# A change to a kernel

A Trainium2 kernel in Tile for eight cores. Each change is traced through the code before it is run; then its result is given, and at the end why.

## The inputs

From the reference program:

~~~python
kernel_name = 'mk_seq_preln_d1_jaxref_r4_edf942'
_drawn_inputs = setup_float32
def setup_float32(seed: int=0):
    np.random.seed(seed)
    _w = jnp.asarray
    def _L0_attn_setup():
        import jax, jax.numpy as jnp
        import numpy as np
        import math
        B, S, D = (8, 512, 256)
        def _trunc_normal(key, shape, fan_in, fan_out):
            std = math.sqrt(2.0 / (fan_in + fan_out))
            return jax.random.truncated_normal(key, -3.0, 3.0, shape, jnp.float32) * std
        key = jax.random.key(0)
        kx, kq, kk, kv, ko = jax.random.split(key, 5)
        return {'in_features': jax.random.normal(kx, (B, S, D), jnp.float32), 'Wq': _trunc_normal(kq, (D, D), D, D), 'Wk': _trunc_normal(kk, (D, D), D, D), 'Wv': _trunc_normal(kv, (D, D), D, D), 'Wo': _trunc_normal(ko, (D, D), D, D)}
    _L0_attn_in = _L0_attn_setup()
    def _L0_ffn_setup():
        import jax, jax.numpy as jnp
        import numpy as np
        E = 8
        D = 256
        H = 512
        TOP_K = 2
        key = jax.random.key(0)
        k_x, k_g, k_w1, k_w2 = jax.random.split(key, 4)
        B, S = (4, 512)
        inp = {'input': jax.random.normal(k_x, (B, S, D), dtype=jnp.float32), 'Wg': jax.random.normal(k_g, (D, E), dtype=jnp.float32) * 0.02, 'W1': jax.random.normal(k_w1, (E, D, H), dtype=jnp.float32) * 0.02, 'b1': jnp.zeros((E, H), dtype=jnp.float32), 'W2': jax.random.normal(k_w2, (E, H, D), dtype=jnp.float32) * 0.02, 'b2': jnp.zeros((E, D), dtype=jnp.float32)}
        return inp
    _L0_ffn_in = _L0_ffn_setup()
    _d = {'L0_attn_in_features': _L0_attn_in['in_features'], 'L0_attn_Wq': _L0_attn_in['Wq'], 'L0_attn_Wk': _L0_attn_in['Wk'], 'L0_attn_Wv': _L0_attn_in['Wv'], 'L0_attn_Wo': _L0_attn_in['Wo'], 'L0_ffn_Wg': _L0_ffn_in['Wg'], 'L0_ffn_W1': _L0_ffn_in['W1'], 'L0_ffn_b1': _L0_ffn_in['b1'], 'L0_ffn_W2': _L0_ffn_in['W2'], 'L0_ffn_b2': _L0_ffn_in['b2']}
    _x0 = _d['L0_attn_in_features']
    _d['L0_attn_in_features'] = jax.random.normal(jax.random.fold_in(jax.random.key(0), 1), (1, 4096, 256), dtype=_x0.dtype)
    del _x0
    return _d
def setup_float32(seed=0):
    import zlib
    import numpy as np
    out = dict(_drawn_inputs(seed))
    spreads = {'L0_ffn_b1': (0.0, 0.365), 'L0_ffn_b2': (0.0, 0.1)}
    factors = {}
    for name, (base, spread) in spreads.items():
        noise = np.random.default_rng([zlib.crc32(name.encode()), seed]).standard_normal(out[name].shape)
        drawn = base * np.exp(spread * noise) if base else spread * noise
        out[name] = jnp.asarray(drawn.astype(out[name].dtype))
    for name, factor in factors.items():
        out[name] = (out[name] * factor).astype(out[name].dtype)
    return out
def setup_inputs():
    return {k: jnp.asarray(v).astype(jnp.bfloat16) for k, v in setup_float32(0).items()}
~~~

## The kernel

This version passes the check below.

~~~python
import contextlib
import ml_dtypes
import numpy as np
import concourse.bass as bass
import concourse.tile as tile
from concourse import bass_isa, mybir
BF = mybir.dt.bfloat16
F32 = mybir.dt.float32
I32 = mybir.dt.int32
U32 = mybir.dt.uint32
ACT = mybir.ActivationFunctionType
ALU = mybir.AluOpType
AX = mybir.AxisListType
EPS = 1e-5
SCALE = 1.0 / 16.0
CAP = 56
BOUND = 70.0
def input_shard_spec():
    return {}
def kernel(tc, ins, outs):
    nc = tc.nc
    x = ins["L0_attn_in_features"][0]
    out = outs[0][0]
    pid = nc.sync.partition_id()
    p = np.arange(128)[:, None]
    mask_np = np.stack([(8 * (p % 16) + p // 16 <= 8 * np.arange(16)[None, :] + c) for c in range(8)])
    mask_tab = nc.inline_tensor(mask_np.astype(ml_dtypes.bfloat16), name="mask_tab")
    cb_np = np.concatenate(
        [
            np.eye(128),
            (p < np.arange(128)[None, :]).astype(np.float64),
            np.broadcast_to(np.arange(1, CAP + 1)[None, :], (128, CAP)),
            np.broadcast_to(np.arange(8)[None, :], (128, 8)),
        ],
        axis=1,
    )
    cb_tab = nc.inline_tensor(cb_np.astype(ml_dtypes.bfloat16), name="cb_tab")
    st = contextlib.ExitStack()
    with st:
        const = st.enter_context(tc.sbuf_pool(name="const", bufs=1))
        work = st.enter_context(tc.sbuf_pool(name="work", bufs=3))
        ptp = st.enter_context(tc.sbuf_pool(name="ptp", bufs=4))
        ps_s = st.enter_context(tc.psum_pool(name="ps_s", bufs=3))
        ps_o = st.enter_context(tc.psum_pool(name="ps_o", bufs=1))
        ps_t = st.enter_context(tc.psum_pool(name="ps_t", bufs=3))
        xq = const.tile([128, 4, 256], BF, name="xq")
        xqv = x.rearrange("(j p c) d -> p j c d", p=128, c=8)
        for js in (slice(0, 1), slice(1, 4)):
            nc.sync.dma_start(out=xq[:, js].unsqueeze(2), in_=xqv[:, js, bass.ds(pid, 1), :])
        EN = mybir.EngineType
        order = tc.manual_schedule(engines={EN.PE, EN.Pool})
        order.__enter__()
        start = tc.manual_schedule(engines={EN.PE, EN.Pool, EN.DVE, EN.Activation})
        start.__enter__()
        epst = const.tile([128, 1], F32, name="epst")
        nc.vector.memset(epst[:], EPS)
        nc.scalar.preload_act_table_set("natural_log_exp_and_others")
        cb = const.tile([128, 128 + 128 + CAP + 8], BF, name="cb")
        nc.scalar.dma_start(out=cb[:], in_=cb_tab[:, :])
        wts = {n: const.tile([128, 2, 256], BF, name=n) for n in ("Wq", "Wk", "Wv", "Wo")}
        def load_w(eng, n):
            eng.dma_start(out=wts[n][:], in_=ins["L0_attn_" + n].rearrange("(t p) d -> p t d", p=128))
        load_w(nc.scalar, "Wq")
        load_w(nc.scalar, "Wk")
        mask = const.tile([128, 16], BF, name="mask")
        nc.sync.dma_start(out=mask[:], in_=mask_tab[bass.ds(pid, 1), :, :].rearrange("o p i -> (o p) i"))
        ident = cb[:, 0:128]
        upper = cb[:, 128:256]
        iota_c = cb[:, 256:256 + CAP]
        iota8 = cb[:, 256 + CAP:264 + CAP]
        wg = const.tile([128, 2, 8], BF, name="wg")
        nc.sync.dma_start(out=wg[:], in_=ins["L0_ffn_Wg"].rearrange("(t p) e -> p t e", p=128))
        b1r = const.tile([32, 128], BF, name="b1r")
        nc.sync.dma_start(out=b1r[:], in_=ins["L0_ffn_b1"].rearrange("e (t p) -> (e t) p", p=128))
        load_w(nc.sync, "Wv")
        load_w(nc.sync, "Wo")
        w1 = const.tile([128, 8, 2, 512], BF, name="w1")
        w2 = const.tile([128, 8, 4, 256], BF, name="w2")
        w1v = ins["L0_ffn_W1"].rearrange("e (t p) h -> p e t h", p=128)
        w2v = ins["L0_ffn_W2"].rearrange("e (t p) d -> p e t d", p=128)
        xnq = [const.tile([128, 256], BF, name="xnq%d" % j) for j in range(4)]
        xnqT = [const.tile([128, 16, 2, 8], BF, name="xnqT%d" % j) for j in range(4)]
        vn = [const.tile([128, 8, 256], BF, name="vn%d" % j) for j in range(4)]
        xnT = [const.tile([128, 8, 256], BF, name="xnT%d" % j) for j in range(4)]
        qT = [const.tile([128, 2, 256], BF, name="qT%d" % h) for h in range(2)]
        res = [const.tile([128, 256], BF, name="res%d" % j) for j in range(4)]
        late = [const.tile([128, 8, 256], BF, name="late%d" % j) for j in range(4)]
        flags = const.tile([1, 8, 8], F32, name="flags")
        every = [const.tile([128, 8, 256], BF, name="every%d" % j) for j in range(4)]
        cc = st.enter_context(tc.collective(replica_groups=[list(range(8))], shared_outs=[v[:] for v in vn + xnT + every + late + [flags]], sems=17))
        def rsqrt(y, v, n):
            ve = work.tile([128, n], F32, name="nv%d" % n)
            nc.scalar.activation(ve[:], v, ACT.Ln, bias=epst[:])
            nc.scalar.activation(y, ve[:], ACT.Exp, scale=-0.5)
        def ln(dst, src, js):
            n = len(js)
            stats = work.tile([128, n, 6], F32, name="stats%d" % n)
            mv = work.tile([128, n, 2], F32, name="mv%d" % n)
            rstd = work.tile([128, n], F32, name="rstd%d" % n)
            for i, j in enumerate(js):
                nc.vector.bn_stats(out=stats[:, i, :], in_=src(j))
                nc.vector.bn_aggr(out=mv[:, i, :], in_=stats[:, i, :])
            rsqrt(rstd[:], mv[:, :, 1], n)
            for i, j in enumerate(js):
                nc.vector.tensor_scalar(out=dst(j), in0=src(j), scalar1=mv[:, i, 0:1], scalar2=rstd[:, i:i + 1], op0=ALU.subtract, op1=ALU.mult)
        warm = const.tile([128, 512], BF, name="warm")
        nc.vector.memset(warm[:], 0.0)
        pw = ps_s.tile([128, 512], F32, name="pw", tag="s")
        def warm_up(n):
            for _ in range(n):
                nc.tensor.matmul(pw[:], lhsT=warm[:, 0:128], rhs=warm[:], start=True, stop=True)
        warm_up(6)
        stats = const.tile([128, 4, 6], F32, name="statsq")
        mv = const.tile([128, 4, 2], F32, name="mvq")
        std = const.tile([128, 4], F32, name="stdq")
        rstd = const.tile([128, 4], F32, name="rstdq")
        M = const.tile([128, 2, 256], BF, name="M")
        def stat(j):
            nc.vector.bn_stats(out=stats[:, j, :], in_=xq[:, j, :])
        def aggr(j):
            nc.vector.bn_aggr(out=mv[:, j, :], in_=stats[:, j, :])
        def root(js):
            nc.scalar.activation(std[:, js], mv[:, js, 1], ACT.Ln, bias=epst[:])
            nc.scalar.activation(rstd[:, js], std[:, js], ACT.Exp, scale=-0.5)
        def norm(j):
            nc.vector.tensor_scalar(out=xnq[j][:], in0=xq[:, j, :], scalar1=mv[:, j, 0:1], scalar2=rstd[:, j:j + 1], op0=ALU.subtract, op1=ALU.mult)
        def turn(j):
            pt = ps_t.tile([128, 2, 128], BF, name="ptq", tag="t")
            for a in range(2):
                nc.tensor.transpose(pt[:, a, :], xnq[j][:, 128 * a:128 * a + 128], ident)
            nc.vector.tensor_copy(xnqT[j][:].rearrange("p b k a -> p k a b"), pt[:].rearrange("p k (a b) -> p k a b", b=16))
            nc.vector.memset(xnq[j][:, 255:256], 1.0)
        def send_keys(j):
            inc = cc.remote_dma_broadcast_einops(xnT[j][:], xnqT[j][:].rearrange("p b k a -> p (b k a)"), remote_sem=cc.sems[j], repeat="R p f -> S p R f")
            cc.wait_inc(cc.sems[j], inc, acquire=[xnT[j][:]])
            inc = cc.remote_dma_broadcast_einops(
                vn[j][:], xnq[j][:], remote_sem=cc.sems[4 + j], repeat="R (a b) d -> S (R b) a d", sizes=dict(a=8, b=16)
            )
            cc.wait_inc(cc.sems[4 + j], inc, acquire=[vn[j][:]])
        def query(j):
            pt = ps_t.tile([128, 2, 128], F32, name="ptq2", tag="t")
            for a in range(2):
                for k in range(2):
                    nc.tensor.matmul(pt[:, a, :], lhsT=M[:, k, 128 * a:128 * a + 128], rhs=xnqT[j][:, :, k, :].rearrange("p b a -> p a b"), start=(k == 0), stop=(k == 1))
            nc.scalar.copy(qT[j // 2][:, :, 128 * (j % 2):128 * (j % 2) + 128], pt[:])
        pm_ = ps_t.tile([128, 2, 256], F32, name="pm_", tag="t")
        for a in range(2):
            for k in range(2):
                nc.tensor.matmul(pm_[:, a, :], lhsT=wts["Wq"][:, k, 128 * a:128 * a + 128], rhs=wts["Wk"][:, k, :], start=(k == 0), stop=(k == 1))
        warm_up(3)
        stat(0)
        aggr(0)
        root(slice(0, 1))
        stat(1)
        aggr(1)
        root(slice(1, 2))
        nc.scalar.copy(M[:], pm_[:])
        for j in (0, 1):
            norm(j)
        for j in (0, 1):
            turn(j)
            send_keys(j)
        query(0)
        query(1)
        stat(2)
        stat(3)
        aggr(2)
        aggr(3)
        root(slice(2, 4))
        warm_up(5)
        norm(2)
        norm(3)
        wvl = const.tile([128, 2, 1], F32, name="wvl")
        wvd = const.tile([128, 2, 256], BF, name="wvd")
        Wov = const.tile([128, 2, 257], BF, name="Wov")
        WoT = const.tile([128, 2, 256], BF, name="WoT")
        b1t = const.tile([128, 32], F32, name="b1t")
        nb1 = const.tile([128, 32], F32, name="nb1")
        def make_wov0():
            ptw = ps_t.tile([128, 2, 256], BF, name="ptw", tag="t")
            for a in range(2):
                for b in range(2):
                    nc.tensor.transpose(ptw[:, a, 128 * b:128 * b + 128], wts["Wo"][:, b, 128 * a:128 * a + 128], ident)
            nc.vector.tensor_copy(WoT[:], ptw[:])
        def make_wov1():
            pt = ps_t.tile([128, 2, 256], F32, name="ptv", tag="t")
            for a in range(2):
                for k in range(2):
                    nc.tensor.matmul(pt[:, a, :], lhsT=wvd[:, k, 128 * a:128 * a + 128], rhs=WoT[:, k, :], start=(k == 0), stop=(k == 1))
            nc.vector.tensor_copy(Wov[:, :, 0:256], pt[:])
            nc.gpsimd.memset(Wov[:, 0, 256:257], 0.0)
            nc.gpsimd.tensor_copy(Wov[:, 1, 256:257], ident[:, 127:128])
            ptb = ps_t.tile([128, 32], BF, name="ptb", tag="t")
            nc.tensor.transpose(ptb[:], b1r[:], ident[:32, :32])
            nc.vector.tensor_copy(b1t[:], ptb[:])
            nc.gpsimd.tensor_scalar(out=nb1[:], in0=b1t[:], scalar1=-1.0, scalar2=None, op0=ALU.mult)
        ones = const.tile([128, 128], BF, name="ones")
        nc.gpsimd.memset(ones[:], 1.0)
        over = const.tile([128, 36], BF, name="over")
        flag = const.tile([1, 8], F32, name="flag")
        flagf = const.tile([1, 8], F32, name="flagf")
        flagi = const.tile([1, 1], I32, name="flagi")
        def check_queries(h):
            qsq = work.tile([128, 2, 256], BF, name="qsq")
            nc.gpsimd.tensor_tensor(out=qsq[:], in0=qT[h][:], in1=qT[h][:], op=ALU.mult)
            yield
            pn = ps_t.tile([128, 2], F32, name="pn", tag="t")
            for t in range(2):
                for k in range(2):
                    nc.tensor.matmul(pn[:, t:t + 1], lhsT=qsq[:, k, 128 * t:128 * t + 128], rhs=ones[:, 0:1], start=(k == 0), stop=(k == 1))
            nc.vector.tensor_scalar(out=over[:, 2 * h:2 * h + 2], in0=pn[:], scalar1=BOUND * BOUND, scalar2=None, op0=ALU.is_gt)
            yield
        def send_flags():
            pf = ps_t.tile([128, 36], F32, name="pf", tag="t")
            nc.tensor.matmul(pf[:], lhsT=ones[:], rhs=over[:], start=True, stop=True)
            nc.vector.reduce_max(flag[:, 0:1], pf[0:1, :], axis=AX.X)
            nc.gpsimd.tensor_copy(flag[:, 1:8], flag[:, 0:1].to_broadcast([1, 7]))
            inc = cc.remote_dma_broadcast_einops(flags[:], flag[:], remote_sem=cc.sems[12], repeat="R p f -> S p R f")
            cc.wait_inc(cc.sems[12], inc, acquire=[flags[:]])
        def read_flags():
            nc.gpsimd.tensor_tensor(out=flagf[:, 0:4], in0=flags[:, 0:4, 0], in1=flags[:, 4:8, 0], op=ALU.add)
            nc.gpsimd.tensor_tensor(out=flagf[:, 4:6], in0=flagf[:, 0:2], in1=flagf[:, 2:4], op=ALU.add)
            nc.gpsimd.tensor_tensor(out=flagf[:, 6:7], in0=flagf[:, 4:5], in1=flagf[:, 5:6], op=ALU.add)
            nc.gpsimd.tensor_scalar(out=flagi[:], in0=flagf[:, 6:7], scalar1=0.0, scalar2=None, op0=ALU.is_gt)
        OT = [const.tile([128, 2, 256], BF, name="OT%d" % h) for h in range(2)]
        o = {}
        marks = {}
        def qk(h, g):
            c0 = max(0, 16 * (g - 16 * h))
            diag = g >= 16 * h
            if g == 0:
                o[h] = [ps_o.tile([128, 256], F32, name="oacc%d" % d, tag="o%d" % d) for d in range(2)]
            s = ps_s.tile([128, 2, 256], F32, name="s")
            for gi in range(2):
                a, b = divmod(g + gi, 8)
                for k in range(2):
                    mm = nc.tensor.matmul(s[:, gi, c0:], lhsT=xnT[a][:].rearrange("p r (b f) -> p (r b) f", f=16)[:, :, 8 * k + b], rhs=qT[h][:, k, c0:], start=(k == 0), stop=(k == 1))
                    marks.setdefault((h, g), mm)
            pT = ptp.tile([128, 2, 256], BF, name="pT")
            nc.scalar.activation(pT[:, :, c0:], s[:, :, c0:], ACT.Exp, scale=SCALE)
            if diag:
                for gi in range(2):
                    cs = c0 + 16 * gi
                    with tc.high_priority() if h == 1 else contextlib.nullcontext():
                        nc.vector.tensor_mul(pT[:, gi, cs:cs + 16], pT[:, gi, cs:cs + 16], mask[:])
            return pT
        def pv(h, g, pT):
            c0 = max(0, 16 * (g - 16 * h))
            diag = g >= 16 * h
            last = 14
            for gi in range(2):
                cs = c0 + (16 * gi if diag else 0)
                for d in range(2):
                    nc.tensor.matmul(o[h][d][:, cs:], lhsT=vn[(g + gi) // 8][:, (g + gi) % 8, 128 * d:128 * d + 128], rhs=pT[:, gi, cs:], start=(g + gi == 0), stop=(g == last and gi == 1))
            if g == last and h == 0:
                finish(0)
        def finish(h):
            nc.vector.tensor_copy(OT[h][:, 0, :], o[h][0][:])
            nc.scalar.copy(OT[h][:, 1, :], o[h][1][:])
        x2 = [const.tile([128, 2, 256], F32, name="x2_%d" % h) for h in range(2)]
        xn2 = [const.tile([128, 2, 256], BF, name="xn2_%d" % h) for h in range(2)]
        G = [const.tile([128, 2, 8, CAP], BF, name="G%d" % h) for h in range(2)]
        ST = [const.tile([128, 2, 4, 128], BF, name="ST%d" % h) for h in range(2)]
        Y = const.tile([128, 4, 2, 256], BF, name="Y")
        htb = [const.tile([128, 4, 2, 64], BF, name="ht%d" % i) for i in range(8)]
        Gsb = [const.tile([128, 4, 2, 64], BF, name="Gs%d" % i) for i in range(4)]
        xg = [const.tile([128, 2, 4, 4, CAP], BF, name="xg%d" % h) for h in range(2)]
        def route_stages(h):
            v = {}
            def project(t):
                v["pj", t] = pt = ps_t.tile([128, 257], F32, name="pj", tag="t")
                for k in range(2):
                    nc.tensor.matmul(pt[:], lhsT=OT[h][:, k, 128 * t:128 * t + 128], rhs=Wov[:, k, :], start=(k == 0), stop=(k == 1))
            def residual():
                rs = work.tile([128, 2], F32, name="rs")
                for t in range(2):
                    nc.vector.reciprocal(rs[:, t:t + 1], v["pj", t][:, 256:257])
                for t in range(2):
                    nc.vector.scalar_tensor_tensor(out=x2[h][:, t, :], in0=v["pj", t][:, 0:256], scalar=rs[:, t:t + 1], in1=xq[:, 2 * h + t, :], op0=ALU.mult, op1=ALU.add)
            def stats2():
                v["stats"] = work.tile([128, 2, 6], F32, name="stats2")
                v["mv"] = work.tile([128, 2, 2], F32, name="mv2")
                for t in range(2):
                    nc.vector.bn_stats(out=v["stats"][:, t, :], in_=x2[h][:, t, :])
                for t in range(2):
                    nc.vector.bn_aggr(out=v["mv"][:, t, :], in_=v["stats"][:, t, :])
                v["rstd"] = work.tile([128, 2], F32, name="rstd2")
                rsqrt(v["rstd"][:], v["mv"][:, :, 1], 2)
            def norm2():
                for t in range(2):
                    nc.vector.tensor_scalar(out=xn2[h][:, t, :], in0=x2[h][:, t, :], scalar1=v["mv"][:, t, 0:1], scalar2=v["rstd"][:, t:t + 1], op0=ALU.subtract, op1=ALU.mult)
            def transposes():
                pt = ps_t.tile([128, 2, 2, 128], BF, name="ptx", tag="t")
                for t in range(2):
                    for k in range(2):
                        nc.tensor.transpose(pt[:, k, t, :], xn2[h][:, t, 128 * k:128 * k + 128], ident)
                v["xT"] = work.tile([128, 2, 2, 128], BF, name="xT")
                (nc.scalar.copy if h else nc.vector.tensor_copy)(v["xT"][:], pt[:])
            def logits():
                pl = ps_t.tile([128, 2, 8], F32, name="pl", tag="t")
                for t in range(2):
                    for k in range(2):
                        nc.tensor.matmul(pl[:, t, :], lhsT=v["xT"][:, k, t, :], rhs=wg[:, k, :], start=(k == 0), stop=(k == 1))
                lg = pl
                v["lg"] = lg
            def choose():
                lg = v["lg"]
                m8 = work.tile([128, 2, 8], F32, name="m8")
                i8 = work.tile([128, 2, 8], U32, name="i8")
                for t in range(2):
                    nc.vector.max(out=m8[:, t, :], in_=lg[:, t, :])
                for t in range(2):
                    nc.vector.max_index(out=i8[:, t, :], in_max=m8[:, t, :], in_values=lg[:, t, :])
                oh = work.tile([128, 2, 2, 8], F32, name="oh")
                nc.vector.tensor_tensor(
                    out=oh[:], in0=iota8.unsqueeze(1).unsqueeze(1).to_broadcast([128, 2, 2, 8]), in1=i8[:, :, 0:2].unsqueeze(3).to_broadcast([128, 2, 2, 8]), op=ALU.is_equal
                )
                mk = work.tile([128, 2, 8], BF, name="mk")
                nc.vector.tensor_add(mk[:], oh[:, :, 0, :], oh[:, :, 1, :])
                v.update(m8=m8, oh=oh, mk=mk)
            def slots():
                v["pp"] = ps_t.tile([128, 2, 8], F32, name="pp", tag="t")
                nc.tensor.matmul(v["pp"][:], lhsT=upper, rhs=v["mk"][:], start=True, stop=True)
            def place():
                pp = v["pp"]
                pm = work.tile([128, 2, 8], BF, name="pm")
                nc.vector.scalar_tensor_tensor(out=pm[:], in0=pp[:], scalar=1.0, in1=v["mk"][:], op0=ALU.add, op1=ALU.mult)
                nc.gpsimd.tensor_scalar(out=over[:, 4 + 16 * h:20 + 16 * h], in0=pm[:].rearrange("p t e -> p (t e)"), scalar1=float(CAP), scalar2=None, op0=ALU.is_gt)
                for t in range(2):
                    nc.vector.tensor_tensor(out=G[h][:, t], in0=iota_c.unsqueeze(1).to_broadcast([128, 8, CAP]), in1=pm[:, t].unsqueeze(2).to_broadcast([128, 8, CAP]), op=ALU.is_equal)
            def soft():
                m8, oh = v["m8"], v["oh"]
                dl = work.tile([128, 2], F32, name="dl")
                nc.vector.tensor_sub(dl[:], m8[:, :, 1], m8[:, :, 0])
                z = work.tile([128, 2], F32, name="z")
                nc.scalar.activation(z[:], dl[:], ACT.Exp)
                s1 = work.tile([128, 2], F32, name="s1")
                s2 = work.tile([128, 2], F32, name="s2")
                nc.vector.tensor_scalar(out=s1[:], in0=z[:], scalar1=1.0, scalar2=None, op0=ALU.add)
                nc.vector.reciprocal(s1[:], s1[:])
                nc.vector.tensor_mul(s2[:], s1[:], z[:])
                v.update(s1=s1, s2=s2)
            def scores():
                oh = v["oh"]
                scb = work.tile([128, 2, 8], BF, name="scb")
                sa = work.tile([128, 2, 8], F32, name="sa")
                sb = work.tile([128, 2, 8], F32, name="sb")
                nc.gpsimd.tensor_tensor(out=sa[:], in0=oh[:, :, 0, :], in1=v["s1"][:].unsqueeze(2).to_broadcast([128, 2, 8]), op=ALU.mult)
                nc.gpsimd.tensor_tensor(out=sb[:], in0=oh[:, :, 1, :], in1=v["s2"][:].unsqueeze(2).to_broadcast([128, 2, 8]), op=ALU.mult)
                nc.gpsimd.tensor_tensor(out=scb[:], in0=sa[:], in1=sb[:], op=ALU.add)
                v["scb"] = scb
                v["Gs"] = []
                for t in range(2):
                    Gs = Gsb[2 * h + t]
                    Gv = G[h][:, t].rearrange("p (k u) c -> p k u c", u=2)
                    sv = scb[:, t].rearrange("p (k u) -> p k u", u=2)
                    for u in range(2):
                        nc.gpsimd.tensor_tensor(out=Gs[:, :, u ^ t, 0:CAP], in0=Gv[:, :, u, :], in1=sv[:, :, u:u + 1].to_broadcast([128, 4, CAP]), op=ALU.mult)
                        nc.gpsimd.tensor_copy(Gs[:, :, u ^ t, CAP:CAP + 2], sv[:, :, u:u + 1].to_broadcast([128, 4, 2]))
                    v["Gs"].append(Gs)
            def gather(t):
                for k in range(2):
                    v["pg", t, k] = pg = ps_s.tile([128, 4, 2, CAP], F32, name="pg", tag="s")
                    nc.tensor.matmul(pg[:], lhsT=xn2[h][:, t, 128 * k:128 * k + 128], rhs=G[h][:, t], start=True, stop=True)
            def take(t):
                for k in range(2):
                    dst = xg[h][:, k, :, 0:4:3, :] if t == 0 else xg[h][:, k, :, 1:3, :]
                    (nc.vector.tensor_copy if k == 0 and (t or not h) else nc.scalar.copy)(dst, v["pg", t, k][:])
            def scatter(t):
                ptS = ps_t.tile([128, 4, 128], BF, name="ptS", tag="t")
                for k in range(4):
                    nc.tensor.transpose(ptS[:, k, :], v["Gs"][t][:, k].rearrange("p u c -> p (u c)"), ident)
                v["ptS", t] = ptS
            def store(t):
                nc.scalar.copy(ST[h][:, t], v["ptS", t][:])
            return v, dict(
                project=project, residual=residual, stats=stats2, norm=norm2, transposes=transposes, logits=logits, choose=choose,
                slots=slots, place=place, soft=soft, scores=scores, gather=gather, take=take, scatter=scatter, store=store,
            )
        po, hts, pys = {}, {}, {}
        for z in htb + Gsb:
            nc.gpsimd.memset(z[:], 0.0)
        nc.gpsimd.memset(Y[:], 0.0)
        b2v = ins["L0_ffn_b2"].rearrange("(o k t) d -> o k t d", o=1, t=2)
        for t in range(2):
            nc.sync.dma_start(out=Y[64 * t + CAP + 1:64 * t + CAP + 2, :, 0, :], in_=b2v[:, :, t, :])
            nc.sync.dma_start(out=Y[64 * t + CAP + 1:64 * t + CAP + 2, :, 1, :], in_=b2v[:, :, 1 - t, :])
        def up(i):
            h, e = divmod(i, 8)
            k, u = divmod(e, 2)
            ht = htb[e]
            ph = ps_s.tile([128, 4, 2, CAP], F32, name="ph", tag="s")
            for m in range(4):
                for d in range(2):
                    nc.tensor.matmul(ph[:, m], lhsT=w1[:, e, d, 128 * m:128 * m + 128], rhs=xg[h][:, d, k, 2 * u:2 * u + 2, :], start=(d == 0), stop=(d == 1))
            hts[i] = ht, ph
        def relu(i):
            e = i % 8
            ht, ph = hts[i]
            nc.vector.tensor_tensor(out=ht[:, :, :, 0:CAP], in0=ph[:], in1=nb1[:, 4 * e:4 * e + 4].unsqueeze(2).unsqueeze(3).to_broadcast([128, 4, 2, CAP]), op=ALU.max)
        def b1_slots():
            for e in range(8):
                nc.gpsimd.tensor_copy(htb[e][:, :, :, CAP:CAP + 1], b1t[:, 4 * e:4 * e + 4].unsqueeze(2).unsqueeze(3).to_broadcast([128, 4, 2, 1]))
        def down(i):
            h, e = divmod(i, 8)
            k, u = divmod(e, 2)
            py = ps_t.tile([128, 256], F32, name="py", tag="t")
            for m in range(4):
                nc.tensor.matmul(py[:], lhsT=hts[i][0][:, m].rearrange("p t c -> p (t c)"), rhs=w2[:, e, m, :], start=(m == 0), stop=(m == 3))
            pys[i] = py
        def evict(i):
            k, u = divmod(i % 8, 2)
            py = pys[i]
            nc.scalar.copy(Y[0:CAP + 1, k, u, :], py[0:CAP + 1, :])
            nc.scalar.copy(Y[64:65 + CAP, k, 1 - u, :], py[64:65 + CAP, :])
        def combine(h, k):
            if k == 0:
                po[h] = [ps_o.tile([128, 256], F32, name="po%d" % t, tag="o%d" % t) for t in range(2)]
            for t in range(2):
                nc.tensor.matmul(po[h][t][:], lhsT=ST[h][:, t, k, :], rhs=Y[:, k, t, :], start=(k == 0), stop=(k == 3))
            if k == 3:
                for t in range(2):
                    j = 2 * h + t
                    nc.vector.tensor_add(res[j][:], po[h][t][:], x2[h][:, t, :])
                    inc = cc.remote_dma_broadcast_einops(every[j][:], res[j][:], remote_sem=cc.sems[8 + j], repeat="R p d -> S p R d")
                    cc.wait_inc(cc.sems[8 + j], inc, acquire=[every[j][:]])
                    nc.sync.dma_start(out=ov[j], in_=every[j][:])
        ov = out.rearrange("(j p c) d -> j p c d", p=128, c=8)
        pairs = [(0, g) for g in range(0, 16, 2)] + [(1, g) for g in (0, 2, 4, 16, 6, 18, 8, 20, 10, 22, 24, 12, 26, 28, 30, 14)]
        rA = route_stages(0)[1]
        rB = route_stages(1)[1]
        ops = dict(finish=finish, up=up, relu=relu, down=down, evict=evict, combine=combine, send_flags=send_flags, read_flags=read_flags)
        ops.update(("A" + n, f) for n, f in rA.items())
        ops.update(("B" + n, f) for n, f in rB.items())
        def steps_of(text):
            for one in text.replace("\n", ",").split(","):
                if one.strip():
                    n, *a = one.split()
                    yield n, *map(int, a)
        def run(text):
            for n, *a in steps_of(text):
                ops[n](*a)
        def load_experts():
            for e in range(8):
                for dd in (nc.sync.dma_start(out=w1[:, e], in_=w1v[:, e]), nc.sync.dma_start(out=w2[:, e], in_=w2v[:, e])):
                    tc.add_manual_dep(dd.ins, marks[(1, 6)].ins.name, mybir.DependencyInfo(mybir.DependencyClass.Sync, mybir.DependencyReason.DATA), reason="weights after the exchange")
        chk = [check_queries(h) for h in range(2)]
        hooks = {
            1: [lambda: query(2), lambda: query(3)], 3: [make_wov0], 5: [make_wov1], 6: [lambda: next(chk[0])], 7: [lambda: next(chk[1]), b1_slots], 11: [lambda: next(chk[0]), lambda: next(chk[1])],
            8: [lambda: run("Aproject 0, Aproject 1, Aresidual, Astats, Anorm")],
            12: [lambda: run("Atransposes")], 13: [lambda: run("Alogits, Achoose")],
            15: [lambda: run("Aslots, Aplace, Asoft, Ascores")], 16: [load_experts],
            17: [lambda: run("Agather 0, Atake 0")], 18: [lambda: run("Agather 1, Atake 1")],
        }
        LOOK = 3
        pts = {i: qk(*pairs[i]) for i in range(LOOK)}
        for j in (2, 3):
            turn(j)
            send_keys(j)
        nc.vector.tensor_copy(wvl[:], wts["Wv"][:, :, 255:256])
        for k in range(2):
            nc.vector.tensor_scalar(out=wvd[:, k, :], in0=wts["Wv"][:, k, :], scalar1=wvl[:, k, :], scalar2=None, op0=ALU.subtract)
        for i in range(len(pairs)):
            if i + LOOK < len(pairs):
                pts[i + LOOK] = qk(*pairs[i + LOOK])
            pv(*pairs[i], pts.pop(i))
            for f in hooks.get(i, []):
                f()
            if i == 1:
                start.__exit__(None, None, None)
        tail = tc.manual_schedule(engines={EN.PE, EN.Pool, EN.DVE, EN.Activation})
        tail.__enter__()
        run("""
            finish 1
            up 0, relu 0, Bproject 0, Bproject 1, Bresidual
            up 1, Ascatter 0, Astore 0, relu 1, down 0, evict 0, Ascatter 1, Bstats, Astore 1
            up 2, relu 2, Bnorm, down 1, evict 1
            up 3, relu 3, down 2, evict 2, combine 0 0, Btransposes
            up 4, relu 4, down 3, evict 3, Blogits, Bchoose
            up 5, relu 5, down 4, evict 4, combine 0 1, Bslots, Bplace
            up 6, relu 6, down 5, evict 5, Bsoft, Bscores, Bgather 0, Btake 0
            up 7, relu 7, Bgather 1, Btake 1, down 6, evict 6, combine 0 2, down 7, evict 7
            up 8, relu 8, combine 0 3, up 9, relu 9, Bscatter 0, Bstore 0, down 8, evict 8, Bscatter 1, Bstore 1
            up 10, relu 10, down 9, evict 9, send_flags
            up 11, relu 11, down 10, evict 10, combine 1 0
            up 12, relu 12, down 11, evict 11
            up 13, relu 13, down 12, evict 12, combine 1 1, read_flags
            up 14, relu 14, down 13, evict 13
            up 15, relu 15, down 14, evict 14, combine 1 2, down 15, evict 15, combine 1 3
        """)
        tail.__exit__(None, None, None)
        order.__exit__(None, None, None)
        def safe_half(h, sl, sl1):
            mneg = sl1.tile([128, 16], F32, name="mneg")
            nc.vector.tensor_scalar(out=mneg[:], in0=mask[:], scalar1=1.0, scalar2=1e30, op0=ALU.subtract, op1=ALU.mult)
            mx = sl1.tile([128, 256], F32, name="mx")
            mall = sl1.tile([128, 256], F32, name="mall")
            oo = [ps_o.tile([128, 256], F32, name="so%d" % d, tag="o%d" % d) for d in range(2)]
            def masked(g):
                c0 = max(0, 16 * (g - 16 * h))
                a, b = divmod(g, 8)
                s = ps_s.tile([128, 256], F32, name="sx", tag="s")
                for k in range(2):
                    nc.tensor.matmul(s[:, c0:], lhsT=xnT[a][:].rearrange("p r (b f) -> p (r b) f", f=16)[:, :, 8 * k + b], rhs=qT[h][:, k, c0:], start=(k == 0), stop=(k == 1))
                sd = sl.tile([128, 256], F32, name="sd")
                nc.vector.tensor_copy(sd[:, c0:], s[:, c0:])
                if g >= 16 * h:
                    nc.vector.tensor_add(sd[:, c0:c0 + 16], sd[:, c0:c0 + 16], mneg[:])
                return c0, sd
            last = 16 * h + 15
            for g in range(last + 1):
                c0, sd = masked(g)
                if g == 0:
                    nc.vector.tensor_copy(mx[:], sd[:])
                else:
                    nc.vector.tensor_max(mx[:, c0:], mx[:, c0:], sd[:, c0:])
            nc.gpsimd.partition_all_reduce(mall[:], mx[:], 128, bass_isa.ReduceOp.max)
            for g in range(last + 1):
                c0, sd = masked(g)
                nc.vector.tensor_sub(sd[:, c0:], sd[:, c0:], mall[:, c0:])
                pT = sl.tile([128, 256], BF, name="pTx")
                nc.scalar.activation(pT[:, c0:], sd[:, c0:], ACT.Exp, scale=SCALE)
                for d in range(2):
                    nc.tensor.matmul(oo[d][:, c0:], lhsT=vn[g // 8][:, g % 8, 128 * d:128 * d + 128], rhs=pT[:, c0:], start=(g == 0), stop=(g == last))
            for d in range(2):
                nc.vector.tensor_copy(OT[h][:, d, :], oo[d][:])
            v, r = route_stages(h)
            for n, *a in steps_of("project 0,project 1,residual,stats,norm,transposes,logits,choose,slots,place,soft,scores"):
                r[n](*a)
            pts = ps_t.tile([8, 2, 128], BF, name="ptsx", tag="t")
            for t in range(2):
                nc.tensor.transpose(pts[:, t, :], v["scb"][:, t, :], ident)
            b2 = sl1.tile([8, 256], BF, name="b2")
            nc.sync.dma_start(out=b2[:], in_=ins["L0_ffn_b2"][:, :])
            scT = sl1.tile([8, 2, 128], BF, name="scT")
            nc.vector.tensor_copy(scT[:], pts[:])
            scf = sl1.tile([128, 2, 8], F32, name="scf")
            nc.vector.tensor_copy(scf[:], v["scb"][:])
            for t in range(2):
                pb = ps_t.tile([128, 256], F32, name="pb", tag="t")
                nc.tensor.matmul(pb[:], lhsT=scT[:, t, :], rhs=b2[:], start=True, stop=True)
                nc.vector.tensor_add(x2[h][:, t, :], x2[h][:, t, :], pb[:])
            for e in range(8):
                ht = sl.tile([128, 4, 256], BF, name="htx")
                for m in range(4):
                    ph = ps_s.tile([128, 256], F32, name="phx", tag="s")
                    for d in range(2):
                        nc.tensor.matmul(ph[:], lhsT=w1[:, e, d, 128 * m:128 * m + 128], rhs=v["xT"][:, d].rearrange("p t q -> p (t q)"), start=(d == 0), stop=(d == 1))
                    nc.scalar.activation(ht[:, m, :], ph[:], ACT.Relu, bias=b1t[:, 4 * e + m:4 * e + m + 1])
                for t in range(2):
                    py = ps_t.tile([128, 256], F32, name="pyx", tag="t")
                    for m in range(4):
                        nc.tensor.matmul(py[:], lhsT=ht[:, m, 128 * t:128 * t + 128], rhs=w2[:, e, m, :], start=(m == 0), stop=(m == 3))
                    nc.vector.scalar_tensor_tensor(out=x2[h][:, t, :], in0=py[:], scalar=scf[:, t, e:e + 1], in1=x2[h][:, t, :], op0=ALU.mult, op1=ALU.add)
            for t in range(2):
                j = 2 * h + t
                rx = sl1.tile([128, 256], BF, name="rx%d" % t)
                nc.vector.tensor_copy(rx[:], x2[h][:, t, :])
                inc = cc.remote_dma_broadcast_einops(late[j][:], rx[:], remote_sem=cc.sems[13 + j], repeat="R p d -> S p R d")
                cc.wait_inc(cc.sems[13 + j], inc, acquire=[late[j][:]])
                nc.sync.dma_start(out=ov[j], in_=late[j][:])
        unsafe = nc.values_load(flagi[:], min_val=0, max_val=1)
        with tc.If(unsafe == 1):
            with tc.sbuf_pool(name="sl", bufs=3) as sl, tc.sbuf_pool(name="sl1", bufs=1) as sl1:
                for h in range(2):
                    safe_half(h, sl, sl1)
~~~

## The check

Each version is built for the chip and then run in the instruction-level simulator with its race detector on. The run must end, and the outputs must be finite and agree with the reference within bounds. A version can fail by a data race, a semaphore race, a deadlock, NaN or inf, wrong values, a read of memory that it has not written, or a refusal by the build. The simulator fills memory that was never written with NaN and refuses most reads of bytes that still belong to an earlier tile. Tile gives a tile its slot at its first write; tiles of one tag take their slots in the order in which the code first writes them, while other ready work may be reordered; a deadlock over slots is found when the kernel is built. The race detector takes semaphore waits and drains, with what follows from them, as order. Queue order serves between TensorE's matmuls and transposes, except in the row-tile case below; on another engine it does not order a compute instruction's write after an earlier compute instruction's read, whatever the distance. It also counts as data races, when nothing orders them, two engines on one PSUM bank and 32-partition quadrant, reads included; two matmuls from different row tiles of one tiling mode into one bank and quadrant; and two Pool instructions in which different Q7 cores both read or both write the same 16 partitions, the cores being counted from each operand's start partition. A wait on an engine's compute instruction covers its earlier compute instructions. Most reads of SBUF or PSUM bytes last written under another tensor's name are refused, padding included.

## Change 1, to the kernel above

~~~diff
--- before.py
+++ after.py
@@ -295,7 +295,7 @@
                     for k in range(2):
                         nc.tensor.transpose(pt[:, k, t, :], xn2[h][:, t, 128 * k:128 * k + 128], ident)
                 v["xT"] = work.tile([128, 2, 2, 128], BF, name="xT")
-                (nc.scalar.copy if h else nc.vector.tensor_copy)(v["xT"][:], pt[:])
+                nc.vector.tensor_copy(v["xT"][:], pt[:])
             def logits():
                 pl = ps_t.tile([128, 2, 8], F32, name="pl", tag="t")
                 for t in range(2):
@@ -329,11 +329,14 @@
                 for t in range(2):
                     nc.vector.tensor_tensor(out=G[h][:, t], in0=iota_c.unsqueeze(1).to_broadcast([128, 8, CAP]), in1=pm[:, t].unsqueeze(2).to_broadcast([128, 8, CAP]), op=ALU.is_equal)
             def soft():
-                m8, oh = v["m8"], v["oh"]
+                m8 = v["m8"]
                 dl = work.tile([128, 2], F32, name="dl")
                 nc.vector.tensor_sub(dl[:], m8[:, :, 1], m8[:, :, 0])
                 z = work.tile([128, 2], F32, name="z")
                 nc.scalar.activation(z[:], dl[:], ACT.Exp)
+                v["z"] = z
+            def norm_soft():
+                z = v["z"]
                 s1 = work.tile([128, 2], F32, name="s1")
                 s2 = work.tile([128, 2], F32, name="s2")
                 nc.vector.tensor_scalar(out=s1[:], in0=z[:], scalar1=1.0, scalar2=None, op0=ALU.add)
@@ -360,7 +363,8 @@
                     v["Gs"].append(Gs)
             def gather(t):
                 for k in range(2):
-                    v["pg", t, k] = pg = ps_s.tile([128, 4, 2, CAP], F32, name="pg", tag="s")
+                    early = h and not t
+                    v["pg", t, k] = pg = (ps_t if early else ps_s).tile([128, 4, 2, CAP], F32, name="pgt" if early else "pg", tag="t" if early else "s")
                     nc.tensor.matmul(pg[:], lhsT=xn2[h][:, t, 128 * k:128 * k + 128], rhs=G[h][:, t], start=True, stop=True)
             def take(t):
                 for k in range(2):
@@ -375,7 +379,7 @@
                 nc.scalar.copy(ST[h][:, t], v["ptS", t][:])
             return v, dict(
                 project=project, residual=residual, stats=stats2, norm=norm2, transposes=transposes, logits=logits, choose=choose,
-                slots=slots, place=place, soft=soft, scores=scores, gather=gather, take=take, scatter=scatter, store=store,
+                slots=slots, place=place, soft=soft, norm_soft=norm_soft, scores=scores, gather=gather, take=take, scatter=scatter, store=store,
             )
         po, hts, pys = {}, {}, {}
         for z in htb + Gsb:
@@ -449,8 +453,8 @@
             1: [lambda: query(2), lambda: query(3)], 3: [make_wov0], 5: [make_wov1], 6: [lambda: next(chk[0])], 7: [lambda: next(chk[1]), b1_slots], 11: [lambda: next(chk[0]), lambda: next(chk[1])],
             8: [lambda: run("Aproject 0, Aproject 1, Aresidual, Astats, Anorm")],
             12: [lambda: run("Atransposes")], 13: [lambda: run("Alogits, Achoose")],
-            15: [lambda: run("Aslots, Aplace, Asoft, Ascores")], 16: [load_experts],
-            17: [lambda: run("Agather 0, Atake 0")], 18: [lambda: run("Agather 1, Atake 1")],
+            15: [lambda: run("Asoft, Aslots, Anorm_soft, Aplace, Ascores")], 16: [load_experts],
+            17: [lambda: run("Agather 0, Atake 0")], 18: [lambda: run("Agather 1, Atake 1")], 22: [lambda: up(0)],
         }
         LOOK = 3
         pts = {i: qk(*pairs[i]) for i in range(LOOK)}
@@ -471,17 +475,16 @@
         tail = tc.manual_schedule(engines={EN.PE, EN.Pool, EN.DVE, EN.Activation})
         tail.__enter__()
         run("""
-            finish 1
-            up 0, relu 0, Bproject 0, Bproject 1, Bresidual
-            up 1, Ascatter 0, Astore 0, relu 1, down 0, evict 0, Ascatter 1, Bstats, Astore 1
-            up 2, relu 2, Bnorm, down 1, evict 1
-            up 3, relu 3, down 2, evict 2, combine 0 0, Btransposes
-            up 4, relu 4, down 3, evict 3, Blogits, Bchoose
-            up 5, relu 5, down 4, evict 4, combine 0 1, Bslots, Bplace
-            up 6, relu 6, down 5, evict 5, Bsoft, Bscores, Bgather 0, Btake 0
-            up 7, relu 7, Bgather 1, Btake 1, down 6, evict 6, combine 0 2, down 7, evict 7
-            up 8, relu 8, combine 0 3, up 9, relu 9, Bscatter 0, Bstore 0, down 8, evict 8, Bscatter 1, Bstore 1
-            up 10, relu 10, down 9, evict 9, send_flags
+            relu 0, finish 1, up 1, relu 1, Bproject 0, Bproject 1, Bresidual, down 0, evict 0, Ascatter 0, Astore 0
+            up 2, Bstats, relu 2, down 1, evict 1, Ascatter 1, Astore 1, Bnorm
+            up 3, relu 3, down 2, evict 2, Btransposes
+            up 4, relu 4, combine 0 0, down 3, evict 3, Blogits, Bchoose, Bsoft
+            up 5, relu 5, down 4, evict 4, Bslots, Bplace, combine 0 1
+            up 6, relu 6, Bnorm_soft, Bscores, down 5, evict 5, Bgather 0, Btake 0
+            up 7, Bgather 1, Btake 1, relu 7, down 6, evict 6
+            up 8, relu 8, down 7, evict 7, combine 0 2
+            up 9, relu 9, down 8, evict 8, combine 0 3
+            up 10, relu 10, Bscatter 0, Bstore 0, down 9, evict 9, Bscatter 1, Bstore 1, send_flags
             up 11, relu 11, down 10, evict 10, combine 1 0
             up 12, relu 12, down 11, evict 11
             up 13, relu 13, down 12, evict 12, combine 1 1, read_flags
@@ -525,7 +528,7 @@
             for d in range(2):
                 nc.vector.tensor_copy(OT[h][:, d, :], oo[d][:])
             v, r = route_stages(h)
-            for n, *a in steps_of("project 0,project 1,residual,stats,norm,transposes,logits,choose,slots,place,soft,scores"):
+            for n, *a in steps_of("project 0,project 1,residual,stats,norm,transposes,logits,choose,slots,place,soft,norm_soft,scores"):
                 r[n](*a)
             pts = ps_t.tile([8, 2, 128], BF, name="ptsx", tag="t")
             for t in range(2):
~~~

### Trace

1. The diff, hunk by hunk.
 - `transposes`: the xT copy is on VectorE for both halves (tag "t" bank ptx, work tile xT).
 - `soft` is cut in two: `soft` keeps dl and z and stores `v["z"]`; `norm_soft` makes s1 and s2.
 - `gather`: for h=1, t=0 the two pg tiles go to pool ps_t, tag "t".
 - The dict gains `norm_soft`.
 - Hook 15 is reordered; hook 22 gains `up(0)`.
 - The tail text is re-ordered through the row of up 10.
 - `safe_half` adds norm_soft to its list.

2. Names. `steps_of` yields "Anorm_soft" as one word, and `ops.update(("A" + n, f) ...)` registers it from the dict key `norm_soft`; "Anorm" stays a separate key. `norm_soft` reads `v["z"]`, set by `soft`, and still ends in `v.update(s1=s1, s2=s2)`, which `scores` reads. The order soft before norm_soft before scores holds at hook 15, in the tail (rows of up 4 and up 6) and in safe_half. The dropped local `oh` is read from v again in `scores`. Closed.

3. The xT copy. `nc.vector.tensor_copy(v["xT"][:], pt[:])` has a PSUM bf16 source and an SBUF bf16 destination. The Trainium skill's PSUM page lets VectorE read PSUM at any dtype aligned to its size. The bytes are 2*2*128*2 = 1024 per partition, in one bank. The half h=0 used this very form. Values are the same. Closed.

4. The pgt tiles. Shape [128, 4, 2, 56] F32 is 448*4 = 1792 bytes, under the 2 KiB bank, so tag "t" does not grow past a bank. The pools stay at 3 + 2 + 3 = 8 banks. `early = h and not t` is 0 for half 0, False for (1,1), True for (1,0). `take(0)` with h=1: `k == 0 and (t or not h)` is false, so both copies are `nc.scalar.copy` from PSUM to SBUF; legal. The destination `xg[1][:, k, :, 0:4:3, :]` is [128,4,2,56], as the source. Closed.

5. Is hook 22 reached, and is its data there? `range(0, 16, 2)` gives 8 pairs and the h=1 list 16, so indices 0 to 23. The last qk, 23, is issued at i=20. Hook 22 runs after pv(22), before pv(23). `up(0)` reads w1[:, 0], whose DMA is traced at hook 16. The DMA's manual dependency is on `marks[(1, 6)]`, which is pair index 12, traced at i=9, earlier in PE order. So PE waiting at up(0) for w1 waits on nothing behind itself. xg[0][:, d, 0, 0:2] needs columns 0 and 1: column 0 comes from take 0 (0:4:3), column 1 from take 1 (1:3), hooks 17 and 18. Closed.

6. Does ph0 held across pv(23) starve tag "s"? Order of first writes: qk20, pg, pg (17), qk21, pg, pg (18), qk22, qk23, ph0, then ph1. No qk comes after ph0, and pv writes tag o banks only. ph0's slot needs an earlier one freed by an exp or a take, neither of which depends on up(0). `relu 0` is the tail's first VectorE work, and `hts[0]` is set by then. nb1 comes from hook 5, b1_slots from hook 7, the htb memsets from before the loop. Closed.

7. Tail, first rows. PE: up 1, pj0, pj1, py0, ptS0. VectorE: relu 0, OT copy, relu 1, residual. ScalarE: OT copy, evict 0, store 0. Project needs both OT copies, which need only pv(23). pj0, pj1 and py0 fill the three "t" slots; ptS0 takes whichever is freed by residual or evict 0, neither of which waits on ptS0. Next row: bn_stats, Ln and Exp follow store 0 on ScalarE, and Bnorm stands after relu 2 on VectorE. PE goes up 2, py1, ptS1, up 3, with ph3 using relu 0's slot. No cycle.

8. Middle rows, tag "t": py2, ptx, py3, pl, py4, pp, py5, pgt0, pgt1, py6. Each needs a "t" slot that an earlier tile has freed. Releases of pgt are ScalarE takes placed after evict 5; evict 5 needs down 5, which precedes the gathers on PE. G[1] is made by Bplace, before relu 6 on VectorE. No cycle.

9. Is tag "s" short at up 7? The order is ph6, ph7, pg10, pg11, with relu 7 after Btake 1. relu 6 frees ph6 earlier on VectorE, so ph7, pg10 and pg11 hold exactly three slots and none waits on relu 7. Take 1 copies k=0 on VectorE and k=1 on ScalarE. Then relu 7 runs. up 8 needs a slot and xg[1] complete: both takes are issued ahead of it. One more tile there would have closed a cycle; none exists. Closed.

10. Combine order against Y. combine 0 0 (pair k=0) needs evict 0 and 1, and ST[0] from store 0 and store 1: all placed in the two rows before. combine 0 1 needs evict 2, 3 and follows evict 4. combine 0 2 needs 4, 5 and follows evict 7. combine 0 3 needs 6, 7 and follows evict 8. Does evict 8 spoil Y before that? It writes `Y[..., k=0, ...]`, last read by combine 0 0; combine 0 3 reads k=3. Later, combine 1 0 follows evict 10 and both Bstore steps; evict 10 writes k=1, already read by combine 0 1. Right values.

11. The o banks: combine 0 0 first writes po[0] after finish 1 has read o[1]; combine 1 0 follows combine 0 3, whose adds free po[0]. htb: relu 8 overwrites htb[0] after down 0 has read it; relu 9 overwrites htb[1] after down 1. Closed.

12. Pool and collectives. Pool order in the tail is Bplace's over, Bscores, then send_flags after combine 0 3, with read_flags in row up 13. That is the same relative order, with the same semaphores 8, 9, then 12. `over` is complete before pf: check_queries ran by hook 11, both place steps earlier. Bscatter reads Gsb[2] and Gsb[3], written in row up 6, four rows before. The work tiles dl, z, s1, s2, m8 and oh have three buffers for two halves; the longer life of z stays within that. Closed.

13. Bank sharing between engines: every moved PSUM read (ph0 by relu, pgt by ScalarE, ptx by VectorE) is of a named tile written by TensorE, and each tile has a bank to itself, so Tile's dependencies order write, read and reuse. No new unwritten bytes: htb column CAP+1 and the Y rows beyond CAP still come from memsets and DMAs traced before the tail.

14. Weighing. No fault was found. The riskiest new place is the row of up 7, with three live "s" tiles; `relu 6` standing before Btake 1 on VectorE closes it. Next is `up(0)` inside the attention loop, closed by the last qk being at i=20. The forecast is that the version passes.

Verdict before the run: it passes the check (chance of passing: 90 in 100).

### Result

The version passed the check.

## Why change 1 passed

A near version read memory that it had not written, or went out of bounds:

~~~text
concourse.bass_interp.WorkerFailure: Worker process crashed during simulation: 1 (exit code 1), 2 (exit code 1), 3 (exit code 1), 4 (exit code 1), 5 (exit code 1), 6 (exit code 1), 7 (exit code 1)
Worker 1 raised RuntimeError: Attempt to read data for sbuf tensor G0_270 (id: 72) accessed memory that's uninitialized
(The other workers' errors are in this exception's `raised`, and on stderr.)
~~~

From that version to this one:

~~~diff
--- before.py
+++ after.py
@@ -454,5 +454,5 @@
             8: [lambda: run("Aproject 0, Aproject 1, Aresidual, Astats, Anorm")],
             12: [lambda: run("Atransposes")], 13: [lambda: run("Alogits, Achoose")],
-            15: [lambda: run("Asoft, Aslots, Anorm_soft, Ascores, Aplace")], 16: [load_experts],
+            15: [lambda: run("Asoft, Aslots, Anorm_soft, Aplace, Ascores")], 16: [load_experts],
             17: [lambda: run("Agather 0, Atake 0")], 18: [lambda: run("Agather 1, Atake 1")], 22: [lambda: up(0)],
         }
~~~

The change cuts `soft` in two and reorders hook 15, so the place most easily broken is the order of `place` and `scores` there. `place` makes G: `nc.vector.tensor_tensor(out=G[h][:, t], ...)`. `scores` reads it on Pool through `Gv = G[h][:, t].rearrange(...)`, with `in0=Gv[:, :, u, :]`. No other line writes G; the early memsets of `htb + Gsb` and Y do not cover it.

The near version ran "Asoft, Aslots, Anorm_soft, Ascores, Aplace". Its `scores` read G[0] before any writer had been traced, so no earlier write existed to wait for. The message names `G0_270` as uninitialized, and the only line that differs is hook 15. The instruction is not named; likely it is the first Gv multiply.

Here "Aplace, Ascores" restores the order, so the Pool read depends on the VectorE write. The second half has "Bslots, Bplace" in the row of up 5 and "Bnorm_soft, Bscores" in the next; `safe_half` lists place before scores too. The rule comes from the message and the check: for most reads, this one on Pool among them, a tile must be written before it is read. Tile orders accesses by the code as traced and supplies no missing producer.

On a chip. No chip run of this version is shown, and a pass in the simulator leaves that open.

The trace in hindsight. The forecast was right, but no step closes the deciding pair for the first half. Step 2 tests soft, norm_soft, scores; step 8 says G[1] is made by Bplace, and step 12 orders Bplace before Bscores. Aplace before Ascores at hook 15 is never traced.

Step 7 is false in "bn_stats, Ln and Exp follow store 0 on ScalarE": bn_stats is `nc.vector.bn_stats`. Step 10 is false in "all placed in the two rows before": evict 0 and store 0 stand in the tail's first row, three rows ahead of combine 0 0; evict 1 and store 1 stand two ahead. Neither alters the order found. Step 9's "One more tile there would have closed a cycle" is unsupported: take 1 copies k=0 on VectorE before relu 7 and k=1 on ScalarE, so a further "s" tile could take a slot that one of these copies frees without waiting on relu 7. Step 14 named the row of up 7 as riskiest; the pass shows the slots there suffice.

To carry over. When named stages that share tiles are reordered, list for each moved stage every tile it reads, such as G in `scores`, and check in each sequence, both halves and the fallback, that its writer is traced first.
